# A change to a kernel

A Trainium2 kernel in raw Bass. Each change is traced through the code before it is run; then its result is given, and at the end why.

## The inputs

From the reference program:

~~~python
kernel_name = 'mk_vit_tower_cls_d1_tok_img512_r4_df463e'
~~~

The reference program's inputs, by name, type and shape:

~~~text
x: float32 [16, 1, 128, 128]
cls_tok: float32 [1, 1, 128]
L0_tok_W1_w: float32 [128, 256]
L0_tok_W1_b: float32 [128]
L0_tok_W1_sw: float32 [128, 256]
L0_tok_W1_sb: float32 [128]
L0_tok_W2_w: float32 [128, 256]
L0_tok_W2_b: float32 [128]
L0_tok_W2_sw: float32 [128, 256]
L0_tok_W2_sb: float32 [128]
L0_tok_W3_w: float32 [128, 128]
L0_tok_W3_b: float32 [128]
L0_tok_eps_in1: float32 [256]
L0_tok_eps_out1: float32 [128]
L0_tok_eps_in2: float32 [256]
L0_tok_eps_out2: float32 [128]
L0_attn_w_qkv: float32 [128, 384]
L0_attn_w_out: float32 [128, 128]
L0_attn_b_out: float32 [128]
L0_attn_norm_g: float32 [1, 8, 1, 1]
L0_attn_norm_b: float32 [1, 8, 1, 1]
L0_ffn_router_w: float32 [128, 8]
L0_ffn_w1: float32 [8, 128, 512]
L0_ffn_b1: float32 [8, 512]
L0_ffn_w2: float32 [8, 512, 128]
L0_ffn_b2: float32 [8, 128]
L0_ffn_gamma: float32 [8, 128]
L0_ffn_beta: float32 [8, 128]
~~~

## The kernel

This version passes the check below. Parts that the changes do not touch are left out, as marked.

~~~python
# ... lines 1 to 3 stand in the diff
from concourse import mybir
F32 = mybir.dt.float32
I32 = mybir.dt.int32
U32 = mybir.dt.uint32
ALU = mybir.AluOpType
ACT = mybir.ActivationFunctionType
AX = mybir.AxisListType
P = 128
IMAGES, SIDE, PATCH = 16, 128, 16
GRID = SIDE // PATCH
PATCHES = GRID * GRID
TOKENS = IMAGES * PATCHES
FEATURES = PATCH * PATCH
HALVES = FEATURES // P
TILES = TOKENS // P
CLS = TILES // 2
NT = TILES + 1
BANK = 512
CHUNKS = TOKENS // BANK
CT = TILES // CHUNKS
HEADS, HD = 8, 16
HP = HEADS // 2
KEYS = PATCHES + 1
GROUPS = 4
VW = 2 * HD + 2
GT = TILES // GROUPS
GI = IMAGES // GROUPS
# ... lines 31 to 37 stand in the diff
SLOTS = (K * (TOKENS + 1) + EXPERTS * (P - 1)) // P
NOWHERE = 16384
SKIP = 1 << 20
PACK = HIDDEN + FT + 2 * P
NW, AHEAD, FIRST_ROWS, ROW_SEMS = 10, 5, 8, 16
LN1_EPS, LN2_EPS, ATT_EPS, MOE_EPS = 1e-5, 1e-5, 1e-8, 1e-6
# ... lines 44 to 48 left out
def columns(spec):
    at, found = 0, {}
# ... lines 51 to 56 left out
def vit_tower(nc, patches, noise, body, b1, w1b1, w2, gb2, out):
    ctx = ExitStack()
    with ctx:
        def sb(name, shape, dtype=F32):
            return ctx.enter_context(nc.sbuf_tensor(name, shape, dtype))
        def sem(name):
            return ctx.enter_context(nc.semaphore(name))
        rows = nc.dram_tensor("rows", (EXPERTS * SEG * P, ROW), F32, kind="Internal").ap()
# ... lines 65 to 80 left out
        D = sb("D", [P, GROUPS, HP, GI, PATCHES])
        SQ = sb("SQ", [P, GROUPS, HP, GI, PATCHES])
# ... lines 83 to 94 left out
        table_scrap = sb("table_scrap", [P, 4])
        zeros = sb("zeros", [P, P])
        h = sb("h", [P, NT, P])
# ... lines 98 to 106 stand in the diff
        kTm = sb("kTm", [P, IMAGES, 2, PATCHES])
        vb = sb("vb", [P, IMAGES, HP, VW])
# ... lines 109 to 113 left out
        after = sb("after", [P, PATCHES])
# ... lines 115 to 135 left out
        acc = sb("acc", [P, NT, P])
        x2k = sb("x2k", [P, NT, K, ROW])
        x2 = x2k[:, :, 0, 0:P]
        x2T = last_parts[:, 2 * TOKENS:3 * TOKENS]
        x2T_cls = sb("x2T_cls", [P, 1])
        blank = sb("blank", [P, SEG, ROW])
        ones = sb("ones", [P, P])
        upto = sb("upto", [P, P])
# ... lines 144 to 153 left out
        dlt = sb("dlt", [P, NT])
        ex = sb("ex", [P, NT])
        den = sb("den", [P, NT])
        hot = sb("hot", [P, K, NT, EXPERTS])
        chosen = [sb(f"chosen{c}", [P, EXPERTS, b - a]) for c, (a, b) in enumerate(ROUTED)]
        upto_tile = [sb(f"upto_tile{c}", [P, EXPERTS, b - a]) for c, (a, b) in enumerate(ROUTED)]
# ... lines 160 to 162 left out
        row_at = sb("row_at", [P, K, NT], U32)
# ... lines 164 to 173 left out
        gate_k = sb("gate_k", [P, K, NT, EXPERTS])
        gate = sb("gate", [P, NT, EXPERTS])
        gateT = sb("gateT", [P, P])
        moe_eps = sb("moe_eps", [P, 1])
# ... lines 178 to 186 stand in the diff
        D_flat = D[:, :, :, :, :].rearrange("p g h i k -> p (g h i k)")
        packed = [(D_flat, last_parts)[b % 2][:, b // 2 * PACK:(b // 2 + 1) * PACK] for b in range(NW)]
        back_sb = SQ_flat[:, 0:K * NT * P].rearrange("p (k t d) -> p k t d", k=K, d=P)
# ... lines 190 to 202 left out
        ps = ctx.enter_context(nc.psum_tensor("ps", [P, 8, BANK], F32))
# ... lines 204 to 206 left out
        def bd(name, rows=P):
            a, b = BODY_AT[name]
            return body_sb[0:rows, a:b]
# ... lines 210 to 212 left out
        ident = bd("ident")
# ... lines 214 to 218 left out
        consts_set, pow_const = sem("consts_set"), sem("pow_const")
        gate_ps, inner_ps = sem("gate_ps"), sem("inner_ps")
        gate_read, exp_done, mish_dve, gn_done, gT_done = (
# ... lines 222 to 228 stand in the diff
        neg_set, vb_zero, pick_zero, after_iota, after_set, tab_set = (
            sem("neg_set"), sem("vb_zero"), sem("pick_zero"), sem("after_iota"), sem("after_set"), sem("tab_set"))
        head_set, head_row = sem("head_set"), sem("head_row")
        scores_ps, D_done, squared, o_ps, sums_ps, vsum_ps = (
            sem("scores_ps"), sem("D_done"), sem("squared"), sem("o_ps"), sem("sums_ps"), sem("vsum_ps"))
# ... lines 234 to 240 stand in the diff
            sem("logits_ps"), sem("lg_done"), sem("topped"), sem("top_index"), sem("top_cast"))
        dlt_done, exp_gate, den_done, gate_set = sem("dlt_done"), sem("exp_gate"), sem("den_done"), sem("gate_set")
        hot_done, chosen_done, upto_done, place_ps = sem("hot_done"), sem("chosen_done"), sem("upto_done"), sem("place_ps")
# ... lines 244 to 248 left out
        zeros_set = sem("zeros_set")
        packed_up, tables_set, upto_set = sem("packed_up"), sem("tables_set"), sem("upto_set")
        dispatched, cls_dispatched = sem("dispatched"), sem("cls_dispatched")
# ... lines 252 to 254 left out
        hid_ps, hid_done = sem("hid_ps"), sem("hid_done")
        y_ps, y_done, y_stats, y_var, y_sd, y_rs, y_gain, u_done, z_done = (
# ... lines 257 to 269 stand in the diff
            if j >= ROW_SEMS:
# ... lines 271 to 281 stand in the diff
            sp.dma_start(noise_sb[:, NF0:NOISE_W], noise[:, NF0:NOISE_W]).then_inc(factors_in, 16)
            for k in range(2):
                sp.dma_start(noise_weights(noise_sb[:, 0:NF0])[:, :, k, :], noise_weights(noise[:, 0:NF0])[:, :, k, :]).then_inc(noise_in[k], 16)
                sp.dma_start(xT[:, k, :, :], patches[:, k, :, :]).then_inc(patches_in[k], 16)
            sp.dma_start(body_sb[:, :], body).then_inc(body_in, 16)
            sp.dma_start(w2_all[:, :, :, :], w2).then_inc(w2_loaded, 16)
# ... lines 288 to 314 left out
            for j in range(AHEAD, SLOTS):
                if j + FIRST_ROWS - AHEAD < SLOTS:
                    tile_j = sp.value_load(tile_of[0:1, j + FIRST_ROWS - AHEAD:j + FIRST_ROWS - AHEAD + 1],
                                           min_val=0, max_val=EXPERTS * SEG - 1)
# ... lines 319 to 334 stand in the diff
            nc.gpsimd.memset(blank[:, :, :], 0.0).then_inc(blank_set, 1)
            nc.gpsimd.iota(x2k[:, :, :, P].bitcast(U32), [[1, NT], [NT, K]], 0, K * NT).then_inc(tables_set, 1)
            nc.gpsimd.iota(upto[:, :], [[1, P]], 0, -1, allow_small_or_imprecise_dtypes=True).then_inc(upto_set, 1)
            nc.gpsimd.iota(seg_at[:, :], [[SEG * P, EXPERTS]], -NOWHERE, 0, allow_small_or_imprecise_dtypes=True).then_inc(tables_set, 1)
            nc.gpsimd.iota(thr[:, :], [[P, NT]], 0, 0, allow_small_or_imprecise_dtypes=True).then_inc(tables_set, 1)
# ... lines 340 to 364 stand in the diff
            for c in range(CHUNKS):
                at = CHUNK_AT[c]
                nc.gpsimd.tensor_tensor(hb[:, at:at + CT, :], h[:, at:at + CT, :],
                                        tab[:, :].unsqueeze(1).to_broadcast([P, CT, P]), ALU.add).then_inc(hb_done, 1)
# ... lines 369 to 389 stand in the diff
                pool.wait_ge(pack_loaded[j % NW], 16 * (j // NW + 1))
                if j >= 3:
                    pool.wait_ge(y_done, j - 2)
                nc.gpsimd.tensor_tensor(xgb[j % 3][:, :], xg[j][:, 0:P], packed[j % NW][:, HIDDEN + FT + P:PACK],
                                        ALU.add).then_inc(xgb_done, 1)
            def send(j):
                pool.wait_ge(z_done, j + 1)
                nc.gpsimd.indirect_dma_start(
                    back, bass.IndirectOffsetOnAxis(ap=xg[j][:, P:P + 1].bitcast(U32), axis=0), z[j], None,
                    bounds_check=P * K * NT - 1, oob_is_err=False).then_inc(z_sent, 16)
# ... lines 400 to 406 left out
        def _(act):
# ... lines 408 to 414 left out
            def gate_parts(c):
                sl = slice(c * BANK, (c + 1) * BANK)
                act.wait_ge(gate_ps, c + 1)
                nc.scalar.activation(e_sb[:, sl], ps[:, 2 * c, :], ACT.Exp, bias=b_noisy[:, 0:1]).then_inc(exp_done, 1)
                nc.scalar.activation(g_sb[:, sl], ps[:, 2 * c, :], ACT.Identity, bias=b_noisy[:, 0:1]
                                     ).then_inc(gate_read, 1)
            act.wait_ge(b_done, 1)
# ... lines 422 to 427 stand in the diff
            act.wait_ge(cls_ps, 1)
            nc.scalar.activation(v_cls_b[:, :], ps[:, 7, 2:3], ACT.Copy, scale=bd("b_col")).then_inc(cls_done, 1)
            nc.scalar.copy(q_cls[:, :], ps[:, 7, 1:2]).then_inc(cls_done, 1)
            act.wait_ge(cls_done, 1)
            act.wait_ge(tables_set, TABLES)
            nc.scalar.activation(v_rep[:, :], ones[:, :], ACT.Copy, scale=v_cls_b[:, 0:1]).then_inc(cls_done, 1)
# ... lines 434 to 450 left out
            def copy_v(g):
                act.wait_ge(v_ps, g + 1)
                act.wait_ge(after_set, 8)
                for a in range(2):
                    rows64 = slice(PATCHES * a, PATCHES * (a + 1))
                    nc.scalar.copy(
                        vb[rows64, g * GI:(g + 1) * GI, :, HD * a:HD * (a + 1)].rearrange("p i h d -> p (i h) d"),
                        ps[rows64, V_BANK[g], :].rearrange("p (n e d) -> p n e d", e=2, d=HD)[:, :, a, :]).then_inc(v_done, 1)
            def square(g):
                act.wait_ge(D_done, g + 1)
# ... lines 461 to 477 stand in the diff
            root(0)
            root(1)
            copy_oT(0)
# ... lines 481 to 515 stand in the diff
                load_rows(act, j, first_tiles[j])
            def units(j):
# ... lines 518 to 520 left out
                for f in range(FT):
                    act.wait_ge(hid_ps, 2 * j + f // 2 + 1)
                    nc.scalar.activation(hid[j % 2][:, f, :], ps[:, 2 + 2 * (j % 2) + f // 2, f % 2 * P:(f % 2 + 1) * P], ACT.Relu,
                                         bias=packed[j % NW][:, HIDDEN + f:HIDDEN + f + 1]).then_inc(hid_done, 1)
# ... lines 525 to 530 left out
            for j in range(SLOTS + 2):
                if j >= 2:
                    deviation(j - 2)
                if j < SLOTS:
                    units(j)
# ... lines 536 to 549 stand in the diff
            nc.vector.scalar_tensor_tensor(out=f_abs[:, :], in0=raw, scalar=-1.0, in1=raw, op0=ALU.mult, op1=ALU.max
                                           ).then_inc(f_abs_done, 1)
# ... lines 552 to 565 left out
            nc.vector.tensor_tensor(b_noisy[:, :], nz("sb"), fz("eo_col"), ALU.mult).then_inc(f_done, 1)
# ... lines 567 to 580 left out
            nc.vector.memset(acc[:, CLS, :], 0.0).then_inc(consts_set, 1)
            def stats(src, sem_done, n, tiles=LN_TILES):
                a, b = tiles[n]
                for t in range(a, b):
                    nc.vector.bn_stats(st[:, t, :], src[:, t, :]).then_inc(sem_done[0], 1)
                dve.wait_ge(sem_done[0], 1 + n * (b - a) if n else 1)
# ... lines 587 to 595 stand in the diff
            def recip_of(c):
                n, m, r = n_sb[:, c * BANK:(c + 1) * BANK], m_sb[:, c * BANK:(c + 1) * BANK], r_sb[:, c * BANK:(c + 1) * BANK]
                pair = pairs[:, :]
                nc.vector.scalar_tensor_tensor(out=pair[:, 0:2 * Q], in0=n[:, 0:2 * Q], scalar=2.0, in1=m[:, 2 * Q:4 * Q],
                                               op0=ALU.add, op1=ALU.mult).then_inc(recip_steps, 1)
# ... lines 601 to 615 left out
            def mish_start(c):
                sl = slice(c * BANK, (c + 1) * BANK)
# ... lines 618 to 693 left out
            nc.vector.tensor_tensor(hb[0:1, CLS, :], bd("cls", 1), bd("bout", 1), ALU.add).then_inc(consts_set, 1)
            heads = body_sb[:, BODY_AT["g_tab"][0]:BODY_AT["b_tab"][1]].rearrange("p (s h) -> p s h", s=2)
            for a in range(2):
                nc.vector.tensor_scalar(gb_tmp[:, :, :, a], heads, ident[:, PATCHES * a:PATCHES * a + 1], None, ALU.mult
                                        ).then_inc(head_set, 1)
            nc.vector.tensor_tensor(posb[:, :], bd("pos"), bd("b3"), ALU.add).then_inc(consts_set, 1)
# ... lines 700 to 708 stand in the diff
            nc.vector.tensor_tensor(acc[0:1, CLS, :], ps[0:1, 7, P:2 * P], hb[0:1, CLS, :], ALU.add).then_inc(acc_done, 1)
            dve.wait_ge(after_set, 8)
            nc.vector.scalar_tensor_tensor(out=tab[:, :], in0=ps[:, 7, P:2 * P], scalar=n_col[:, 0:1], in1=bd("bout"),
                                           op0=ALU.mult, op1=ALU.add).then_inc(tab_set, 1)
# ... lines 713 to 718 left out
            def residual_sums(g):
                at = GROUP_AT[g]
                dve.wait_ge(hb_done, g // 2 + 1)
                dve.wait_ge(proj_ps, g + 2)
                nc.vector.tensor_tensor(acc[:, at:at + GT, :], ps[:, 6 + g % 2, GT * P:2 * GT * P].rearrange("p (t d) -> p t d", d=P),
                                        hb[:, at:at + GT, :], ALU.add).then_inc(acc_done, 1)
# ... lines 725 to 744 stand in the diff
                nc.vector.tensor_tensor(dlt[:, a:b], top[:, a:b, 1], top[:, a:b, 0], ALU.subtract).then_inc(dlt_done, 1)
                for t in range(a, b):
                    nc.vector.max_index(top_at[:, t, :], top[:, t, :], lg[:, t, :]).then_inc(top_index, 1)
                dve.wait_ge(top_index, b)
                nc.vector.tensor_copy(top_atf[:, a:b, :], top_at[:, a:b, 0:K]).then_inc(top_cast, 1)
            def rank_tables(c):
                a, b = ROUTED[c]
                n = b - a
                dve.wait_ge(top_cast, c + 1)
                for k in range(K):
# ... lines 755 to 761 stand in the diff
                nc.vector.tensor_tensor(chosen[c][:, :, :].rearrange("p e t -> p t e"), hot[:, 0, a:b, :], hot[:, 1, a:b, :], ALU.add
                                        ).then_inc(chosen_done, 1)
                dve.wait_ge(chosen_done, c + 1)
                nc.vector.tensor_tensor_scan(upto_tile[c][:, :, :].rearrange("p e t -> p (e t)"), keep[c][:, :, :].rearrange("p e t -> p (e t)"),
                                             chosen[c][:, :, :].rearrange("p e t -> p (e t)"), 0.0, ALU.mult, ALU.add
                                             ).then_inc(upto_done, 1)
            def gates(c):
                a, b = ROUTED[c]
                dve.wait_ge(exp_gate, c + 1)
                nc.vector.tensor_scalar(den[:, a:b], ex[:, a:b], 1.0, None, ALU.add).then_inc(den_done, 1)
                dve.wait_ge(den_done, 2 * c + 1)
                nc.vector.reciprocal(x2k[:, a:b, 0, P + 1], den[:, a:b]).then_inc(den_done, 1)
                dve.wait_ge(den_done, 2 * c + 2)
                nc.vector.tensor_tensor(x2k[:, a:b, 1, P + 1], ex[:, a:b], x2k[:, a:b, 0, P + 1], ALU.mult).then_inc(gate_set, 1)
            def places(c):
                a, b = ROUTED[c]
                n = b - a
                dve.wait_ge(place_ps, c + 1)
                nc.vector.tensor_tensor(place[:, a:b, :], ps[:, RANK_BANK[c], 0:EXPERTS * n].rearrange("p (e t) -> p t e", t=n),
                                        seg_at[:, :].unsqueeze(1).to_broadcast([P, n, EXPERTS]), ALU.add).then_inc(place_done, 1)
                dve.wait_ge(place_done, c + 1)
                nc.vector.tensor_tensor(hot_place[:, :, a:b, :], hot[:, :, a:b, :],
                                        place[:, a:b, :].unsqueeze(1).to_broadcast([P, K, n, EXPERTS]), ALU.mult
                                        ).then_inc(place_k_done, 1)
                dve.wait_ge(place_k_done, 2 * c + 1)
                nc.vector.tensor_reduce(place_k[:, :, a:b], hot_place[:, :, a:b, :], AX.X, ALU.add).then_inc(place_k_done, 1)
                dve.wait_ge(place_k_done, 2 * c + 2)
                nc.vector.tensor_scalar(row_at[:, :, a:b], place_k[:, :, a:b], float(NOWHERE), None, ALU.add).then_inc(row_at_done, 1)
# ... lines 790 to 796 stand in the diff
                nc.vector.tensor_reduce(tiles_of[:, :], over[:, :, :], AX.X, ALU.add).then_inc(count_steps, 1)
                step(2)
                nc.vector.tensor_tensor_scan(tiles_upto[:, :], ones[:, 0:EXPERTS], tiles_of[:, :], 0.0, ALU.mult, ALU.add
                                             ).then_inc(count_steps, 1)
                nc.vector.tensor_scalar(spare[:, :], tiles_of[:, :], -1.0, float(SEG), ALU.mult, ALU.add).then_inc(count_steps, 1)
# ... lines 802 to 812 left out
                nc.vector.tensor_reduce(tile_f[:, :], skipped[:, :, :], AX.X, ALU.add).then_inc(count_steps, 1)
                step(8)
                nc.vector.tensor_tensor(tile_f[:, :], tile_f[:, :], slot[:, :], ALU.add).then_inc(count_steps, 1)
# ... lines 816 to 850 stand in the diff
                                        x2k[:, :, k, P + 1:P + 2].to_broadcast([P, NT, EXPERTS]), ALU.mult).then_inc(gate_k_done, 1)
            dve.wait_ge(gate_k_done, 2)
            nc.vector.tensor_tensor(gate[:, :, :], gate_k[:, 0, :, :], gate_k[:, 1, :, :], ALU.add).then_inc(gates_done, 1)
            dve.wait_ge(beta_ps, 1)
            for c in range(CHUNKS):
                at = CHUNK_AT[c]
# ... lines 857 to 883 left out
            for j in range(SLOTS + 2):
# ... lines 885 to 887 left out
                    statistics(j - 2)
# ... lines 889 to 899 stand in the diff
            mm = nc.tensor.matmul
            def project(c, k, done):
                for half in range(HALVES):
                    last = mm(ps[:, 2 * c + k, :], w_noisy[:, 2 * k + half, :], xT[:, c, half, :],
                              start=(half == 0), stop=(half == HALVES - 1))
                last.then_inc(done, 1)
# ... lines 906 to 916 left out
            def keep_warm(n, bank):
                for _ in range(n):
                    mm(ps[:, bank, 0:P], zeros[:, :], zeros[:, :], start=True, stop=True)
# ... lines 920 to 934 left out
            def embed(c):
                pe.wait_ge(body_in, 16)
                pe.wait_ge(gT_done, 2 * (c + 1))
                for t in range(CT * c, CT * (c + 1)):
                    last = mm(ps[:, 4 + c, (t % CT) * P:(t % CT + 1) * P], gT[:, t * P:(t + 1) * P], bd("w3T"),
                              start=True, stop=True)
# ... lines 941 to 947 stand in the diff
                    pe.wait_ge(xn_done, t + 2)
                    last = nc.tensor.transpose(ps[:, XN_BANK[c], (t % CT) * P:(t % CT + 1) * P], xn[:, CHUNK_AT[c] + t % CT, :], ident)
                last.then_inc(xnT_ps, 1)
            def q_and_k(c):
                pe.wait_ge(xnT_done, c + 2)
                pe.wait_ge(*[(gT_done, 2), (D_done, 2)][c])
# ... lines 954 to 956 left out
            def values(g):
# ... lines 958 to 963 left out
                for i in range(GI):
                    last = mm(ps[:, V_BANK[g], i * P:(i + 1) * P],
                              xsT[:, GI * g + i, :, :].rearrange("p a r -> p (a r)"), bd("wv"), start=True, stop=True)
                last.then_inc(v_ps, 1)
            def scores(g):
# ... lines 969 to 976 left out
                for i in range(GI):
                    n = GI * g + i
                    for h_ in range(HP):
                        rows = slice(32 * h_, 32 * (h_ + 1))
                        last = mm(ps[:, h_, i * PATCHES:(i + 1) * PATCHES], kTm[rows, n, :, :], qT[rows, n, :],
                                  start=True, stop=True)
                last.then_inc(scores_ps, 1)
            def sum_values(g):
                pe.wait_ge(after_set, 8)
# ... lines 986 to 991 stand in the diff
                              vb[:, n, :, 0:2 * HD], start=True, stop=True)
                last.then_inc(vsum_ps, 1)
            def weigh(g):
                pe.wait_ge(D_done, g + 1)
# ... lines 996 to 1001 stand in the diff
                    n = GI * g + i
                    for h_ in range(HP):
                        at = (i // 2 * HP + h_) * VW
                        last = mm(ps[PATCHES * (i % 2):PATCHES * (i % 2 + 1), 4 + g % 2, at:at + VW], D[:, g, h_, i, :], vb[:, n, h_, :],
                                  start=True, stop=True)
                last.then_inc(o_ps, 1)
            def sum_squares(g):
                pe.wait_ge(squared, g + 1)
                for i in range(GI):
                    for h_ in range(HP):
                        at = GT * HP * VW + (i // 2 * HP + h_) * 2
                        last = mm(ps[PATCHES * (i % 2):PATCHES * (i % 2 + 1), 4 + g % 2, at:at + 2], SQ[:, g, h_, i, :], pick[:, :],
                                  start=True, stop=True)
                last.then_inc(sums_ps, 1)
            def turn_mixed(g):
                pe.wait_ge(mixed_done, g + 1)
                for t in range(GT):
                    last = nc.tensor.transpose(ps[:, 4 + g % 2, (GT + t) * P:(GT + t + 1) * P], mixed[g % 2][:, t, :], ident)
                last.then_inc(oT_ps, 1)
            def output(g):
                pe.wait_ge(oT_done, g + 1)
                for t in range(GT):
# ... lines 1024 to 1029 stand in the diff
            keep_warm(KEEP_WARM[1], 6)
            turn_norm(0)
# ... lines 1032 to 1048 left out
            output(0)
            turn_mixed(1)
# ... lines 1051 to 1107 stand in the diff
            pe.wait_ge(gateT_done, 1)
            pe.wait_ge(beta_sel_done, 1)
            for c in range(CHUNKS):
                mm(ps[:, [1, 2][c], :], gateT[0:E1, :], beta_sel[0:E1, CHUNK_AT[c]:CHUNK_AT[c] + CT, :].rearrange("p t d -> p (t d)"),
                   start=True, stop=True)
            mm(ps[0:1, 5, 0:P], gateT[0:E1, 0:1], beta_sel[0:E1, CLS, :], start=True, stop=True).then_inc(beta_ps, 1)
# ... lines 1114 to 1118 left out
            def first_product(j):
# ... lines 1120 to 1123 left out
                for f in range(FT):
                    last = mm(ps[:, 2 + 2 * (j % 2) + f // 2, f % 2 * P:(f % 2 + 1) * P], packed[j % NW][:, f * P:(f + 1) * P],
# ... lines 1126 to 1128 left out
            def second_product(j):
# ... lines 1130 to 1132 left out
                for f in range(FT):
                    pe.wait_ge(hid_done, FT * j + f + 1)
                    last = mm(ps[:, 6 + j % 2, 0:P], hid[j % 2][:, f, :],
# ... lines 1136 to 1190 left out
        return np.repeat(vec.reshape(HP, 2).T, PATCHES, axis=0)
# ... lines 1192 to 1197 left out
        router=a["L0_ffn_router_w"], g_tab=head_table(norm_g), b_tab=head_table(norm_b),
# ... lines 1199 to 1215 left out
~~~

## The check

Each version is built for the chip and then run in the instruction-level simulator with its race detector on. The run must end, and the outputs must be finite and agree with the reference within bounds. A version can fail by a data race, a semaphore race, a deadlock, NaN or inf, wrong values, a read of memory that it has not written, or a refusal by the build. The simulator fills memory that was never written with NaN and refuses most reads of bytes that still belong to an earlier tile. The race detector takes semaphore waits and drains, with what follows from them, as order. Queue order serves between TensorE's matmuls and transposes, except in the row-tile case below; on another engine it does not order a compute instruction's write after an earlier compute instruction's read, whatever the distance. It also counts as data races, when nothing orders them, two engines on one PSUM bank and 32-partition quadrant, reads included; two matmuls from different row tiles of one tiling mode into one bank and quadrant; and two Pool instructions in which different Q7 cores both read or both write the same 16 partitions, the cores being counted from each operand's start partition. A wait on an engine's compute instruction covers its earlier compute instructions. Most reads of SBUF or PSUM bytes last written under another tensor's name are refused, padding included.

## Change 1, to the kernel above

~~~diff
--- before.py
+++ after.py
@@ -1,3 +1,4 @@
+import math
 from contextlib import ExitStack
 import numpy as np
 import concourse.bass as bass
@@ -31,7 +32,12 @@
 EXPERTS, HIDDEN = 8, 512
 FT = HIDDEN // P
 CHUNK_AT = [0, CLS + 1]
-ROUTED = [(0, CLS + 1), (CLS + 1, NT)]
+ROUTED = [(0, CLS + 1), (CLS + 1, CLS + 1 + CT // 2), (CLS + 1 + CT // 2, NT)]
+PARTS = len(ROUTED)
+PART_AT, PART_T = [0, CLS + 1, CLS + 1 + CT // 2], [CT, CT // 2, CT // 2]
+PATCH_TILE = [0, CT, CT + CT // 2]
+PIECES = [(0, 2), (2, CLS + 1), (CLS + 1, CLS + 3), (CLS + 3, NT)]
+PIECE_AT = [0, 2, CLS + 1, CLS + 3]
 K = 2
 SEG = NT
 ROW = P + 2
@@ -98,9 +104,10 @@
         hb = sb("hb", [P, NT, P])
         st = sb("st", [P, NT, 6])
         mv = sb("mv", [P, NT, 2])
-        ve = sb("ve", [P, NT])
+        ln_dev = sb("ln_dev", [P, NT])
         rstd = sb("rstd", [P, NT])
-        minus_half = sb("minus_half", [P, NT])
+        e_base = sb("e_base", [P, NT])
+        ln_eps = sb("ln_eps", [P, 2])
         xn = sb("xn", [P, NT, P])
         xsT = sb("xsT", [P, IMAGES, 2, PATCHES])
         qT = sb("qT", [P, IMAGES, PATCHES])
@@ -178,9 +185,9 @@
         w2_all = sb("w2_all", [P, EXPERTS, FT, P])
         V_BANK = [6, 7, 2, 3]
         Q_BANK, K_BANK, XN_BANK = [0, 0], [1, 1], [6, 5]
-        WARM, KEEP_WARM, REWARM = 16, [10, 4, 6], 32
-        TABLES = 8
-        X2_BANK, LG_BANK, RANK_BANK, COUNT_BANK, GATE_BANK = [0, 3], [1, 5], [2, 4], 6, 7
+        WARM, KEEP_WARM, REWARM = 16, [6, 4, 6, 4, 3], 32
+        TABLES = 6 + PARTS
+        X2_BANK, LG_BANK, RANK_BANK, COUNT_BANK, GATE_BANK = [5, 0, 4], [7, 1, 5], [2, 3, 6], 0, 7
         LN_TILES = [(CLS, CLS + 1), (0, CT), (CLS + 1, NT)]
         GROUP_AT = [CHUNK_AT[g // 2] + GT * (g % 2) for g in range(GROUPS)]
         LN2_TILES = [(CLS, CLS + 1)] + [(a, a + GT) for a in GROUP_AT]
@@ -222,7 +229,7 @@
             sem("gate_read"), sem("exp_done"), sem("mish_dve"), sem("gn_done"), sem("gT_done"))
         recip_steps = sem("recip_steps")
         h_ps, h_done, hb_done = sem("h_ps"), sem("h_done"), sem("hb_done")
-        ln_stats, ln_ve, ln_rstd = sem("ln_stats"), sem("ln_ve"), sem("ln_rstd")
+        ln_stats, ln_sd, ln_rstd = sem("ln_stats"), sem("ln_sd"), sem("ln_rstd")
         xn_done, xnT_ps, xnT_done = sem("xn_done"), sem("xnT_ps"), sem("xnT_done")
         q_ps, k_ps, v_ps, cls_ps = sem("q_ps"), sem("k_ps"), sem("v_ps"), sem("cls_ps")
         q_done, k_done, v_done, cls_done = sem("q_done"), sem("k_done"), sem("v_done"), sem("cls_done")
@@ -234,7 +241,7 @@
         head_steps, ss_done, sd_done, mixed_done, oT_ps, oT_done = (
             sem("head_steps"), sem("ss_done"), sem("sd_done"), sem("mixed_done"), sem("oT_ps"), sem("oT_done"))
         proj_ps, acc_done = sem("proj_ps"), sem("acc_done")
-        ln2_stats, ln2_ve, ln2_rstd, x2_done = sem("ln2_stats"), sem("ln2_ve"), sem("ln2_rstd"), sem("x2_done")
+        ln2_stats, ln2_sd, ln2_rstd, x2_done = sem("ln2_stats"), sem("ln2_sd"), sem("ln2_rstd"), sem("x2_done")
         x2T_ps, x2T_done = sem("x2T_ps"), sem("x2T_done")
         x2T_cls_done, x2_twice = sem("x2T_cls_done"), sem("x2_twice")
         logits_ps, lg_done, topped, top_index, top_cast = (
@@ -257,13 +264,13 @@
             sem("y_ps"), sem("y_done"), sem("y_stats"), sem("y_var"), sem("y_sd"), sem("y_rs"), sem("y_gain"),
             sem("u_done"), sem("z_done"))
         z_sent = sem("z_sent")
-        back_in, first_added, both_added, stored = [sem("back_in0"), sem("back_in1")], sem("first_added"), sem("both_added"), sem("stored")
+        back_in, first_added, both_added, stored = [sem(f"back_in{n}") for n in range(len(PIECES))], sem("first_added"), sem("both_added"), sem("stored")
         bn1_done, bn2_done = sem("bn1_done"), sem("bn2_done")
         def noise_weights(x):
             return x.rearrange("p (s k n) -> p s k n", s=2, k=2)
-        def store_stripe(queue, c, b):
-            queue.dma_start(out[2 * CT * c + b:2 * CT * (c + 1):2, 1:KEYS, :].rearrange("t r d -> r t d"),
-                            acc[PATCHES * b:PATCHES * (b + 1), CHUNK_AT[c]:CHUNK_AT[c] + CT, :]).then_inc(stored, 16)
+        def store_stripe(queue, n, b):
+            queue.dma_start(out[4 * n + b:4 * (n + 1):2, 1:KEYS, :].rearrange("t r d -> r t d"),
+                            acc[PATCHES * b:PATCHES * (b + 1), PIECE_AT[n]:PIECE_AT[n] + 2, :]).then_inc(stored, 16)
         def load_rows(queue, j, tile_j):
             queue.wait_ge(cls_dispatched, 16 * K)
             queue.wait_ge(dispatched, 16 * K * TILES)
@@ -271,11 +278,11 @@
                 queue.wait_ge(xg_loaded[j % ROW_SEMS], 16)
             queue.dma_start(xg[j][:, :], rows.rearrange("(t p) d -> t p d", p=P)[bass.ds(tile_j, 1), :, :]
                             .rearrange("a p d -> (a p) d")).then_inc(xg_loaded[j % ROW_SEMS], 16)
-        def load_back(queue, c):
-            a, b = ROUTED[c]
+        def load_back(queue, n):
+            a, b = PIECES[n]
             queue.wait_ge(z_sent, 16 * SLOTS)
             queue.dma_start(back_sb[:, :, a:b, :], back.rearrange("(p k t) d -> p k t d", k=K, t=NT)[:, :, a:b, :]
-                            ).then_inc(back_in[c], 16)
+                            ).then_inc(back_in[n], 16)
         block = ctx.enter_context(nc.Block())
         @block.sync
         def _(sp):
@@ -319,16 +326,17 @@
                     load_rows(sp, j + FIRST_ROWS - AHEAD, tile_j)
                 load_pack(j)
             load_back(sp, 0)
-            sp.wait_ge(both_added, 1)
-            store_stripe(sp, 0, 0)
-            sp.dma_start(out[:, 0:1, :].rearrange("t r d -> r t d"),
-                         acc[0:1, CLS:CLS + 1, :].to_broadcast([1, IMAGES, P])).then_inc(stored, 16)
-            sp.wait_ge(both_added, 2)
-            store_stripe(sp, 1, 0)
-            sp.wait_ge(stored, 16 * (2 * CHUNKS + 1))
+            load_back(sp, 2)
+            for n in range(len(PIECES)):
+                sp.wait_ge(both_added, n + 1)
+                store_stripe(sp, n, 0)
+                if n == 1:
+                    sp.dma_start(out[:, 0:1, :].rearrange("t r d -> r t d"),
+                                 acc[0:1, CLS:CLS + 1, :].to_broadcast([1, IMAGES, P])).then_inc(stored, 16)
+            sp.wait_ge(stored, 16 * (2 * len(PIECES) + 1))
         @block.gpsimd
         def _(pool):
-            nc.gpsimd.memset(minus_half[:, :], -0.5).then_inc(pow_const, 1)
+            nc.gpsimd.memset(e_base[:, :], math.e).then_inc(pow_const, 1)
             nc.gpsimd.iota(after_raw[:, :], [[1, PATCHES]], 0, -1, allow_small_or_imprecise_dtypes=True).then_inc(after_iota, 1)
             nc.gpsimd.iota(n_raw[:, :], [[0, 1]], 2, 1, allow_small_or_imprecise_dtypes=True).then_inc(after_iota, 1)
             nc.gpsimd.memset(vb[:, :, :, :], 0.0).then_inc(vb_zero, 1)
@@ -340,25 +348,15 @@
             nc.gpsimd.iota(slot[:, :], [[1, SLOTS]], 0, 0, allow_small_or_imprecise_dtypes=True).then_inc(tables_set, 1)
             nc.gpsimd.iota(iota[:, :, :], [[0, NT], [1, EXPERTS]], 0, 0, allow_small_or_imprecise_dtypes=True).then_inc(upto_set, 1)
             nc.gpsimd.memset(ones[:, :], 1.0).then_inc(tables_set, 1)
-            for c in range(CHUNKS):
+            for c in range(PARTS):
                 nc.gpsimd.memset(keep[c][:, :, :], 1.0).then_inc(upto_set, 1)
-            pool.wait_ge(upto_set, 4)
+            pool.wait_ge(upto_set, 2 + PARTS)
             nc.gpsimd.tensor_scalar(upto[:, :], upto[:, :], 0.0, -1.0, ALU.is_gt, ALU.add).then_inc(tables_set, 1)
-            for c in range(CHUNKS):
+            for c in range(PARTS):
                 nc.gpsimd.memset(keep[c][:, :, 0:1], 0.0).then_inc(tables_set, 1)
             pool.wait_ge(blank_set, 1)
             nc.gpsimd.memset(blank[:, :, P:P + 1].bitcast(U32), SKIP).then_inc(blank_set, 1)
             pool.wait_ge(pow_const, 1)
-            def ln_power(stats, ve_sem, out_sem, eps, n, tiles=LN_TILES):
-                a, b = tiles[n]
-                pool.wait_ge(stats, n + 1)
-                nc.gpsimd.tensor_scalar(ve[:, a:b], mv[:, a:b, 1], eps, None, ALU.add).then_inc(ve_sem, 1)
-                pool.wait_ge(ve_sem, n + 1)
-                nc.gpsimd.tensor_tensor(rstd[:, a:b], ve[:, a:b], minus_half[:, a:b], ALU.pow).then_inc(out_sem, 1)
-            ln_power(ln_stats, ln_ve, ln_rstd, LN1_EPS, 0)
-            ln_power(ln_stats, ln_ve, ln_rstd, LN1_EPS, 1)
-            ln_power(ln2_stats, ln2_ve, ln2_rstd, LN2_EPS, 0)
-            ln_power(ln_stats, ln_ve, ln_rstd, LN1_EPS, 2)
             pool.wait_ge(tab_set, 1)
             pool.wait_ge(h_done, 2)
             pool.wait_ge(xn_done, NT)
@@ -369,21 +367,31 @@
             nc.gpsimd.tensor_tensor(beta_sel[0:E1, :, :], bd("beta_rep", E1).unsqueeze(1).to_broadcast([E1, NT, P]),
                                     bd("sel", E1).unsqueeze(2).to_broadcast([E1, NT, P]), ALU.mult
                                     ).then_inc(beta_sel_done, 1)
-            for g in range(GROUPS):
-                ln_power(ln2_stats, ln2_ve, ln2_rstd, LN2_EPS, g + 1, LN2_TILES)
-            def dispatch(c):
+            def exp_gates(c):
+                a, b = ROUTED[c]
+                pool.wait_ge(dlt_done, c + 1)
+                nc.gpsimd.tensor_tensor(ex[:, a:b], e_base[:, a:b], dlt[:, a:b], ALU.pow).then_inc(exp_gate, 1)
+            def dispatch(t, c):
                 pool.wait_ge(row_at_done, c + 1)
                 pool.wait_ge(gate_set, c + 1)
                 pool.wait_ge(x2_twice, c + 1)
-                for t in range(CHUNK_AT[c], CHUNK_AT[c] + CT):
-                    for k in range(K):
-                        nc.gpsimd.indirect_dma_start(
-                            rows, bass.IndirectOffsetOnAxis(ap=row_at[:, k, t:t + 1], axis=0), x2k[:, t, k, :], None,
-                            bounds_check=EXPERTS * SEG * P - 1, oob_is_err=False).then_inc(dispatched, 16)
+                for k in range(K):
+                    nc.gpsimd.indirect_dma_start(
+                        rows, bass.IndirectOffsetOnAxis(ap=row_at[:, k, t:t + 1], axis=0), x2k[:, t, k, :], None,
+                        bounds_check=EXPERTS * SEG * P - 1, oob_is_err=False).then_inc(dispatched, 16)
             pool.wait_ge(rows_blank, 16 * EXPERTS)
             pool.wait_ge(tables_set, TABLES)
-            dispatch(0)
-            dispatch(1)
+            exp_gates(0)
+            dispatch(0, 0)
+            dispatch(1, 0)
+            dispatch(2, 0)
+            exp_gates(1)
+            dispatch(3, 0)
+            dispatch(CLS + 1, 1)
+            exp_gates(2)
+            dispatch(CLS + 2, 1)
+            dispatch(CLS + 3, 2)
+            dispatch(CLS + 4, 2)
             pool.wait_ge(back_blank, 16)
             def with_bias(j):
                 pool.wait_ge(xg_loaded[j % ROW_SEMS], 16 * (j // ROW_SEMS + 1))
@@ -422,6 +430,17 @@
             gate_parts(0)
             gate_parts(1)
             nc.scalar.activation(table_scrap[:, 2:3], zeros[:, 0:1], ACT.Sqrt)
+            act.wait_ge(zeros_set, 5)
+            def norm_deviation(n):
+                a, b = LN_TILES[n]
+                act.wait_ge(ln_stats, n + 1)
+                nc.scalar.activation(ln_dev[:, a:b], mv[:, a:b, 1], ACT.Sqrt, bias=ln_eps[:, 0:1]).then_inc(ln_sd, 1)
+            def norm2_deviation(n):
+                a, b = LN2_TILES[n]
+                act.wait_ge(ln2_stats, n + 1)
+                nc.scalar.activation(ln_dev[:, a:b], mv[:, a:b, 1], ACT.Sqrt, bias=ln_eps[:, 1:2]).then_inc(ln2_sd, 1)
+            norm_deviation(0)
+            norm_deviation(1)
             act.wait_ge(xnT_ps, 1)
             nc.scalar.copy(xnT_cls[:, :], ps[:, 7, 0:1]).then_inc(xnT_done, 1)
             nc.scalar.activation(neg_cls[:, :], ps[:, 7, 0:1], ACT.Copy, scale=-1.0).then_inc(neg_set, 1)
@@ -461,17 +480,27 @@
                 nc.scalar.activation(SQ[:, g, :, :, :], D[:, g, :, :, :], ACT.Square).then_inc(squared, 1)
             def root(g):
                 act.wait_ge(ss_done, g + 1)
-                act.wait_ge(zeros_set, 3)
+                act.wait_ge(zeros_set, 5)
                 nc.scalar.activation(sd[:, g, :, :], ss[:, g, :, :], ACT.Sqrt, scale=bd("inv_n"), bias=att_eps[:, 0:1]
                                      ).then_inc(sd_done, 1)
             def copy_oT(g):
                 act.wait_ge(oT_ps, g + 1)
                 nc.scalar.copy(oT[:, g * GT * P:(g + 1) * GT * P], ps[:, 4 + g % 2, GT * P:2 * GT * P]).then_inc(oT_done, 1)
+            def copy_norm2(c):
+                a = PATCH_TILE[c] * P
+                act.wait_ge(x2T_ps, c + 2)
+                nc.scalar.copy(x2T[:, a:a + PART_T[c] * P], ps[:, X2_BANK[c], 0:PART_T[c] * P]).then_inc(x2T_done, 1)
+            def twice(c):
+                a, b = ROUTED[c]
+                act.wait_ge(x2_done, b)
+                nc.scalar.copy(x2k[:, a:b, 1, 0:P], x2k[:, a:b, 0, 0:P]).then_inc(x2_twice, 1)
             copy_norm(0)
             copy_q(0)
             copy_k(0)
             copy_v(0)
             copy_v(1)
+            norm2_deviation(0)
+            norm_deviation(2)
             square(0)
             copy_norm(1)
             square(1)
@@ -481,35 +510,28 @@
             copy_q(1)
             copy_k(1)
             copy_oT(1)
+            norm2_deviation(1)
             copy_v(2)
             copy_v(3)
+            norm2_deviation(2)
             square(2)
+            act.wait_ge(x2T_ps, 1)
+            nc.scalar.copy(x2T_cls[:, :], ps[:, LG_BANK[0], BANK - 1:BANK]).then_inc(x2T_cls_done, 1)
+            copy_norm2(0)
             square(3)
+            twice(0)
             root(2)
             copy_oT(2)
             root(3)
-            def copy_norm2(c):
-                sl = slice(c * BANK, (c + 1) * BANK)
-                act.wait_ge(x2T_ps, c + 2)
-                nc.scalar.copy(x2T[:, sl], ps[:, X2_BANK[c], :]).then_inc(x2T_done, 1)
-                a, b = ROUTED[c]
-                nc.scalar.copy(x2k[:, a:b, 1, 0:P], x2k[:, a:b, 0, 0:P]).then_inc(x2_twice, 1)
-            def exp_gates(c):
-                a, b = ROUTED[c]
-                act.wait_ge(dlt_done, c + 1)
-                nc.scalar.activation(ex[:, a:b], dlt[:, a:b], ACT.Exp).then_inc(exp_gate, 1)
-            nc.scalar.activation(table_scrap[:, 3:4], zeros[:, 0:1], ACT.Exp)
-            act.wait_ge(x2T_ps, 1)
-            nc.scalar.copy(x2T_cls[:, :], ps[:, LG_BANK[0], BANK - 1:BANK]).then_inc(x2T_cls_done, 1)
-            copy_norm2(0)
+            norm2_deviation(3)
             copy_oT(3)
-            exp_gates(0)
             copy_norm2(1)
-            exp_gates(1)
+            norm2_deviation(4)
+            twice(1)
+            copy_norm2(2)
+            twice(2)
             act.wait_ge(gateT_ps, 1)
             nc.scalar.copy(gateT[0:E1, :], ps[0:E1, GATE_BANK, 0:P]).then_inc(gateT_done, 1)
-            nc.scalar.activation(table_scrap[:, 2:3], zeros[:, 0:1], ACT.Sqrt)
-            act.wait_ge(zeros_set, 3)
             act.wait_ge(slots_done, 2)
             first_tiles = [act.value_load(tile_of[0:1, j:j + 1], min_val=0, max_val=EXPERTS * SEG - 1) for j in range(FIRST_ROWS)]
             for j in range(FIRST_ROWS):
@@ -536,14 +558,17 @@
                 if j >= 2:
                     scaled(j - 2)
             load_back(act, 1)
-            for c in range(CHUNKS):
-                act.wait_ge(both_added, c + 1)
-                store_stripe(act, c, 1)
+            load_back(act, 3)
+            for n in range(len(PIECES)):
+                act.wait_ge(both_added, n + 1)
+                store_stripe(act, n, 1)
         @block.vector
         def _(dve):
             nc.vector.memset(zeros[:, :], 0.0).then_inc(zeros_set, 1)
             nc.vector.memset(moe_eps[:, :], MOE_EPS).then_inc(zeros_set, 1)
             nc.vector.memset(att_eps[:, :], ATT_EPS).then_inc(zeros_set, 1)
+            nc.vector.memset(ln_eps[:, 0:1], LN1_EPS).then_inc(zeros_set, 1)
+            nc.vector.memset(ln_eps[:, 1:2], LN2_EPS).then_inc(zeros_set, 1)
             nc.vector.memset(pick[:, :], 0.0).then_inc(pick_zero, 1)
             dve.wait_ge(factors_in, 16)
             raw = noise_sb[:, NF0:NF1]
@@ -587,9 +612,12 @@
                 for t in range(a, b):
                     last = nc.vector.bn_aggr(mv[:, t, :], st[:, t, :])
                 last.then_inc(sem_done[1], 1)
-            def normalise(dst, src, rstd_sem, out_sem, n, tiles=LN_TILES):
+            def normalise(dst, src, sd_sem, rstd_sem, out_sem, n, tiles=LN_TILES):
+                a, b = tiles[n]
+                dve.wait_ge(sd_sem, n + 1)
+                nc.vector.reciprocal(rstd[:, a:b], ln_dev[:, a:b]).then_inc(rstd_sem, 1)
                 dve.wait_ge(rstd_sem, n + 1)
-                for t in range(*tiles[n]):
+                for t in range(a, b):
                     nc.vector.tensor_scalar(dst[:, t, :], src[:, t, :], mv[:, t, 0:1], rstd[:, t:t + 1],
                                             ALU.subtract, ALU.mult).then_inc(out_sem, 1)
             Q = BANK // 4
@@ -700,9 +728,9 @@
             dve.wait_ge(consts_set, 5)
             stats(h, (bn1_done, ln_stats), 0)
             embed(0)
-            normalise(xn, h, ln_rstd, xn_done, 0)
+            normalise(xn, h, ln_sd, ln_rstd, xn_done, 0)
+            normalise(xn, h, ln_sd, ln_rstd, xn_done, 1)
             mish_start(1)
-            normalise(xn, h, ln_rstd, xn_done, 1)
             recip_of(1)
             mish_end(1)
             dve.wait_ge(proj_ps, 1)
@@ -725,20 +753,20 @@
                 dve.wait_ge(acc_done, g + 2)
                 stats(acc, (bn2_done, ln2_stats), g + 1, LN2_TILES)
             def normalise_group(g):
-                normalise(x2, acc, ln2_rstd, x2_done, g + 1, LN2_TILES)
+                normalise(x2, acc, ln2_sd, ln2_rstd, x2_done, g + 1, LN2_TILES)
             def choose(c):
                 a, b = ROUTED[c]
                 n = b - a
                 dve.wait_ge(logits_ps, c + 1)
                 dve.wait_ge(tables_set, TABLES)
-                lo, hi = CHUNK_AT[c], CHUNK_AT[c] + CT
+                lo, hi = PART_AT[c], PART_AT[c] + PART_T[c]
                 nc.vector.tensor_copy(lg[:, lo:hi, :], ps[:, LG_BANK[c], lo * EXPERTS:hi * EXPERTS].rearrange("p (t e) -> p t e", e=EXPERTS)
                                       ).then_inc(lg_done, 1)
                 if c == 0:
                     nc.vector.tensor_copy(lg[:, CLS, :], slot[:, 0:EXPERTS]).then_inc(lg_done, 1)
                     dve.wait_ge(lg_done, 2)
                     nc.vector.tensor_copy(lg[0:1, CLS, :], ps[0:1, LG_BANK[c], CLS * EXPERTS:(CLS + 1) * EXPERTS]).then_inc(lg_done, 1)
-                dve.wait_ge(lg_done, [3, 4][c])
+                dve.wait_ge(lg_done, 3 + c)
                 for t in range(a, b):
                     nc.vector.max(top[:, t, :], lg[:, t, :]).then_inc(topped, 1)
                 dve.wait_ge(topped, b)
@@ -755,7 +783,7 @@
                     nc.vector.tensor_tensor(hot[:, k, a:b, :], iota[:, a:b, :],
                                             top_atf[:, a:b, k:k + 1].to_broadcast([P, n, EXPERTS]), ALU.is_equal
                                             ).then_inc(hot_done, 1)
-                dve.wait_ge(hot_done, [2, 5][c])
+                dve.wait_ge(hot_done, [2, 5, 7][c])
                 if c == 0:
                     nc.vector.tensor_scalar(hot[:, :, CLS, :], hot[:, :, CLS, :], ident[:, 0:1], None, ALU.mult).then_inc(hot_done, 1)
                     dve.wait_ge(hot_done, 3)
@@ -790,7 +818,7 @@
             def slot_tiles():
                 def step(n):
                     dve.wait_ge(count_steps, n)
-                dve.wait_ge(place_ps, 3)
+                dve.wait_ge(place_ps, PARTS + 1)
                 nc.vector.tensor_tensor(over[:, :, :], ps[:, COUNT_BANK, 0:EXPERTS].unsqueeze(2).to_broadcast([P, EXPERTS, NT]),
                                         thr[:, :].unsqueeze(1).to_broadcast([P, EXPERTS, NT]), ALU.is_gt).then_inc(count_steps, 1)
                 step(1)
@@ -816,35 +844,39 @@
                 step(9)
                 nc.vector.tensor_scalar(tile_of[:, 0:SLOTS], tile_f[:, :], float(EXPERTS * SEG - 1), None, ALU.min).then_inc(slots_done, 1)
             evict(0)
-            normalise(x2, acc, ln2_rstd, x2_done, 0)
-            normalise(xn, h, ln_rstd, xn_done, 2)
+            normalise(x2, acc, ln2_sd, ln2_rstd, x2_done, 0)
+            normalise(xn, h, ln_sd, ln_rstd, xn_done, 2)
             evict(1)
             head_sums(0)
             mix(0)
             head_sums(1)
             mix(1)
             residual_sums(0)
+            normalise_group(0)
             residual_sums(1)
             evict(2)
-            normalise_group(0)
             normalise_group(1)
             evict(3)
+            choose(0)
             head_sums(2)
+            rank_tables(0)
             mix(2)
+            gates(0)
             head_sums(3)
+            places(0)
             residual_sums(2)
             mix(3)
             normalise_group(2)
-            choose(0)
             residual_sums(3)
-            rank_tables(0)
-            gates(0)
+            choose(1)
             normalise_group(3)
-            places(0)
-            choose(1)
             rank_tables(1)
             gates(1)
             places(1)
+            choose(2)
+            rank_tables(2)
+            places(2)
+            gates(2)
             slot_tiles()
             for k in range(K):
                 nc.vector.tensor_tensor(gate_k[:, k, :, :], hot[:, k, :, :],
@@ -889,11 +921,10 @@
                 if j >= 2:
                     weighted(j - 2)
             dve.wait_ge(base_done, 3)
-            for c in range(CHUNKS):
-                a, b = ROUTED[c]
-                dve.wait_ge(back_in[c], 16)
+            for n, (a, b) in enumerate(PIECES):
+                dve.wait_ge(back_in[n], 16)
                 nc.vector.tensor_tensor(acc[:, a:b, :], acc[:, a:b, :], back_sb[:, 0, a:b, :], ALU.add).then_inc(first_added, 1)
-                dve.wait_ge(first_added, c + 1)
+                dve.wait_ge(first_added, n + 1)
                 nc.vector.tensor_tensor(acc[:, a:b, :], acc[:, a:b, :], back_sb[:, 1, a:b, :], ALU.add).then_inc(both_added, 1)
         @block.tensor
         def _(pe):
@@ -941,7 +972,7 @@
                 last.then_inc(h_ps, 1)
             def cls_column():
                 pe.wait_ge(x2_done, 1)
-                pe.wait_ge(D_done, GROUPS)
+                pe.wait_ge(acc_done, 3)
                 nc.tensor.transpose(ps[:, LG_BANK[0], BANK - 1:BANK], x2[0:1, CLS, :], ident[0:1, 0:1]).then_inc(x2T_ps, 1)
             def turn_norm(c):
                 for t in range(CT * c, CT * (c + 1)):
@@ -986,6 +1017,8 @@
                 pe.wait_ge(v_done, 2 * (g + 1))
                 if g >= 2:
                     pe.wait_ge(acc_done, g)
+                if g == 3:
+                    pe.wait_ge(lg_done, 3)
                 for i in range(GI):
                     n = GI * g + i
                     last = mm(ps[PATCHES * (i % 2):PATCHES * (i % 2 + 1), 6 + g % 2, i // 2 * P:(i // 2 + 1) * P], after[:, :],
@@ -996,6 +1029,8 @@
                 pe.wait_ge(v_done, 2 * (g + 1))
                 if g == 1:
                     pe.wait_ge(xnT_done, 3)
+                if g == 3:
+                    pe.wait_ge(x2T_done, 1)
                 if g >= 2:
                     pe.wait_ge(oT_done, g - 1)
                 for i in range(GI):
@@ -1024,6 +1059,41 @@
                     last = mm(ps[:, 6 + g % 2, (GT + t) * P:(GT + t + 1) * P], oT[:, (g * GT + t) * P:(g * GT + t + 1) * P], bd("wout"),
                               start=True, stop=True)
                 last.then_inc(proj_ps, 1)
+            def turn_norm2(c):
+                if c == 0:
+                    pe.wait_ge(oT_done, 2)
+                else:
+                    pe.wait_ge(D_done, GROUPS)
+                for i in range(PART_T[c]):
+                    t = PART_AT[c] + i
+                    pe.wait_ge(x2_done, PATCH_TILE[c] + i + 2)
+                    last = nc.tensor.transpose(ps[:, X2_BANK[c], i * P:(i + 1) * P], x2[:, t, :], ident)
+                last.then_inc(x2T_ps, 1)
+            def route(c):
+                pe.wait_ge(x2T_done, c + 1)
+                pe.wait_ge(x2T_cls_done, 1)
+                for i in range(PART_T[c]):
+                    t = PART_AT[c] + i
+                    at = (PATCH_TILE[c] + i) * P
+                    last = mm(ps[:, LG_BANK[c], t * EXPERTS:(t + 1) * EXPERTS], x2T[:, at:at + P], bd("router"), start=True, stop=True)
+                if c == 0:
+                    last = mm(ps[0:1, LG_BANK[c], CLS * EXPERTS:(CLS + 1) * EXPERTS], x2T_cls[:, :], bd("router"), start=True, stop=True)
+                last.then_inc(logits_ps, 1)
+            def rank(c):
+                a, b = ROUTED[c]
+                pe.wait_ge(tables_set, TABLES)
+                n = b - a
+                to = ps[:, RANK_BANK[c], 0:EXPERTS * n]
+                if c == 0:
+                    pe.wait_ge(D_done, GROUPS)
+                for p in range(c):
+                    pe.wait_ge(upto_done, p + 1)
+                    mm(to, ones[:, :], upto_tile[p][:, :, ROUTED[p][1] - ROUTED[p][0] - 1:ROUTED[p][1] - ROUTED[p][0]].to_broadcast([P, EXPERTS, n]),
+                       start=(p == 0), stop=False)
+                pe.wait_ge(chosen_done, c + 1)
+                mm(to, upto[:, :], chosen[c][:, :, :].rearrange("p e t -> p (e t)"), start=(c == 0), stop=False)
+                pe.wait_ge(upto_done, c + 1)
+                mm(to, ones[:, :], upto_tile[c][:, :, :].rearrange("p e t -> p (e t)"), start=False, stop=True).then_inc(place_ps, 1)
             embed(0)
             keep_warm(KEEP_WARM[0], 6)
             class_token()
@@ -1051,57 +1121,33 @@
             values(2)
             values(3)
             output(1)
+            keep_warm(KEEP_WARM[3], 4)
             scores(2)
+            sum_values(2)
+            keep_warm(KEEP_WARM[4], 4)
             scores(3)
-            sum_values(2)
+            cls_column()
+            turn_norm2(0)
             weigh(2)
+            route(0)
             sum_squares(2)
             sum_values(3)
             weigh(3)
+            rank(0)
             sum_squares(3)
             turn_mixed(2)
             output(2)
-            cls_column()
-            def turn_norm2(c):
-                pe.wait_ge(D_done, GROUPS)
-                for t in range(CT * c, CT * (c + 1)):
-                    pe.wait_ge(x2_done, t + 2)
-                    last = nc.tensor.transpose(ps[:, X2_BANK[c], (t % CT) * P:(t % CT + 1) * P], x2[:, CHUNK_AT[c] + t % CT, :], ident)
-                last.then_inc(x2T_ps, 1)
-            def route(c):
-                pe.wait_ge(x2T_done, c + 1)
-                pe.wait_ge(x2T_cls_done, 1)
-                for i in range(CT):
-                    t = CHUNK_AT[c] + i
-                    last = mm(ps[:, LG_BANK[c], t * EXPERTS:(t + 1) * EXPERTS], x2T[:, (CT * c + i) * P:(CT * c + i + 1) * P], bd("router"),
-                              start=True, stop=True)
-                if c == 0:
-                    last = mm(ps[0:1, LG_BANK[c], CLS * EXPERTS:(CLS + 1) * EXPERTS], x2T_cls[:, :], bd("router"), start=True, stop=True)
-                last.then_inc(logits_ps, 1)
-            def rank(c):
-                a, b = ROUTED[c]
-                pe.wait_ge(tables_set, TABLES)
-                n = b - a
-                to = ps[:, RANK_BANK[c], 0:EXPERTS * n]
-                if c == 1:
-                    pe.wait_ge(upto_done, 1)
-                    mm(to, ones[:, :], upto_tile[0][:, :, CLS:CLS + 1].to_broadcast([P, EXPERTS, n]), start=True, stop=False)
-                pe.wait_ge(chosen_done, c + 1)
-                mm(to, upto[:, :], chosen[c][:, :, :].rearrange("p e t -> p (e t)"), start=(c == 0), stop=False)
-                pe.wait_ge(upto_done, c + 1)
-                mm(to, ones[:, :], upto_tile[c][:, :, :].rearrange("p e t -> p (e t)"), start=False, stop=True).then_inc(place_ps, 1)
-            turn_norm2(0)
-            route(0)
             turn_mixed(3)
+            turn_norm2(1)
             output(3)
-            rank(0)
-            turn_norm2(1)
             route(1)
+            turn_norm2(2)
             rank(1)
-            pe.wait_ge(acc_done, GROUPS + 1)
-            for c in range(2):
+            route(2)
+            rank(2)
+            for c in range(PARTS):
                 last = mm(ps[:, COUNT_BANK, 0:EXPERTS], ones[:, :], upto_tile[c][:, :, ROUTED[c][1] - ROUTED[c][0] - 1],
-                          start=(c == 0), stop=(c == 1))
+                          start=(c == 0), stop=(c == PARTS - 1))
             last.then_inc(place_ps, 1)
             pe.wait_ge(gates_done, 1)
             nc.tensor.transpose(ps[0:E1, GATE_BANK, 0:P], gate[:, :, :].rearrange("p t e -> p (t e)"), ident).then_inc(gateT_ps, 1)
~~~

### Trace

1. Hunks in order.
 - Constants: `ROUTED` = (0,5),(5,7),(7,9). `PARTS`=3, `PART_AT`=[0,5,7], `PART_T`=[4,2,2], `PATCH_TILE`=[0,4,6], `PIECES`=(0,2),(2,5),(5,7),(7,9).
 - Buffers: `ln_dev`, `e_base`, `ln_eps` replace `ve`, `minus_half`.
 - Banks: X2 [5,0,4], LG [7,1,5], RANK [2,3,6], COUNT 0, GATE 7; `TABLES`=9.
 - Semaphores: `ln_sd`, `ln2_sd`, four `back_in`.
 - SP and ACT tails: four pieces.
 - Pool: LN powers go, `exp_gates` comes, dispatch is per tile.
 - ACT: deviations by Sqrt; `copy_norm2` and `twice` split and moved.
 - DVE: reciprocal in `normalise`, new order, three parts.
 - PE: new order, new bank waits, extra `keep_warm`.

2. Counts. `tables_set`: x2k iota, seg_at, thr, slot, ones give 5; upto 6; three `keep` columns 9 = `TABLES`. `upto_set` before the Pool wait: upto, iota, three keeps = 5 = `2 + PARTS`. `zeros_set` reaches 5, all from DVE. `lg_done`: 3 after part 0, then 4, 5 = `3 + c`. `hot_done`: 2, masked to 3, then 5, 7. `place_ps`: 3 ranks plus the count = `PARTS + 1`. The `keep` declaration is left out; `chosen` and `upto_tile` follow `ROUTED`.

3. LN path. `norm_deviation(n)` waits `ln_stats` n+1 and writes `ln_dev[:, a:b]`; DVE waits `ln_sd` n+1, writes `rstd` by `reciprocal`, and waits `rstd_sem` n+1 before using it. Is `mv` overwritten while ACT reads it? `stats(acc, ...)` for a tile follows that tile's first `normalise` on DVE, which waited `ln_sd`. Does the second LN overwrite `ln_dev` or `rstd` under a reader? `norm2_deviation` waits `ln2_stats`, raised by a `bn_aggr` later than the first reciprocal. The second reciprocal waits `ln2_sd`, which follows that same `bn_aggr`, and so the old `rstd` reads. `ln_eps` is written before `act.wait_ge(zeros_set, 5)`. For a constant row the root is sqrt(eps), so the reciprocal stays finite.

4. Early order. DVE now normalises LN tiles 1 before `mish_start(1)`. It needs `ln_sd` 2, which ACT gives after `gate_parts(1)`, before the class-token copies. The call of `stats` for n=1 is left out; in the earlier code it had to precede `normalise` 1, and the printed block leaves `embed(0)` or the body of `mish_start`. The latter's name speaks against it, but that line is unseen. Similarly `normalise(x2, ..., 0)` on DVE now needs ACT past `copy_v(1)`, hence PE `values(1)`; the PE position of `values(1)` against `turn_norm(1)` is in left-out lines. The ACT order copy_v(1), square(0), copy_norm(1) fits values first.

5. Middle order, searched for a cycle. ACT `norm2_deviation(1)` waits for `stats` of `residual_sums(0)`, which needs `output(0)` and `mix(1)`; `copy_oT(0)` and `root(1)` stand earlier on ACT. DVE then `normalise_group(0)` and `residual_sums(1)` (`output(1)`, needing `copy_oT(1)`, earlier). `norm2_deviation(2)` follows `copy_v(3)`, so `scores(2)` is not held by it. `evict(2)`, `normalise_group(1)`, `evict(3)` bring `x2_done` to 5; `turn_norm2(0)` waits up to 0+3+2 = 5, after `scores(3)`. No DVE item there needs a later PE item.

6. Part 0 against attention. PE: cls_column, turn_norm2(0), weigh(2), route(0), sum_squares(2), sum_values(3). The last waits `lg_done` 3 from `choose(0)`, which needs `logits_ps` 1 from route(0), already ahead. `weigh(3)` waits `x2T_done` 1; ACT `copy_norm2(0)` comes before `square(3)`. `rank(0)` needs `rank_tables(0)`, which sits on DVE after `head_sums(2)`, whose producers precede it on PE. `gates(0)` needs Pool `exp_gates(0)`, waiting `dlt_done` 1. `places(0)` follows `head_sums(3)`, whose `sum_squares(3)` comes after rank(0) on PE and needs `square(3)`. Then turn_mixed(2) with mix(2), output(2) with copy_oT(2). This drains.

7. Last parts. `turn_norm2(1)` waits `x2_done` 6, 7 (`normalise_group(2)`), then output(3), route(1), `turn_norm2(2)` at 8, 9. DVE `choose(1)` precedes `normalise_group(3)` and needs route(1), which stands before turn_norm2(2). ACT `norm2_deviation(4)` follows copy_norm2(1). Pool `exp_gates(1)` comes after dispatch(2,0), whose waits are part 0's; `exp_gates(2)` after a part-1 dispatch whose `gate_set` 2 and `row_at_done` 2 precede `gates(2)` on DVE. No cycle.

8. PSUM banks; the page on PSUM raises a collision for any two engines on one bank and quadrant. Bank 5: turn_norm2(0) waits `oT_done` 2, the ACT read of bank 5; weigh(3) waits `x2T_done` 1; route(2) comes after output(3), which waited `oT_done` 4. Bank 7: cls_column waits `acc_done` 3 (class, groups 0 and 1), so the read of 7 by `residual_sums(1)` is over; route(0) waits `x2T_cls_done`; sum_values(3) waits `lg_done` 3. Bank 0: turn_norm2(1) waits `D_done` 4; the count follows route(1), which waited `x2T_done` 2.

9. Bank 4: `keep_warm` after output(1) follows output(0)'s wait on `oT_done` 1; turn_norm2(2) follows output(2), which waited `oT_done` 3. Banks 1, 2, 3 are free from `D_done` 4. Bank 6 is the sharp one: `pe.wait_ge(acc_done, GROUPS + 1)` is gone, and rank(2) writes 6, read by `residual_sums(2)`. Is that read ordered? turn_norm2(1) waits `x2_done` 7 from `normalise_group(2)`, later on DVE than that read, and a wait covers earlier instructions. Bank 7 for the gate waits `gates_done`, past `residual_sums(3)`.

10. Rank sums. c=2: p=0 with start, p=1 without, then `upto` and `ones` without; one group in one bank. The broadcast column is the last, index 4 of 5 or 1 of 2. Counting adds all three parts, start only at c=0.

11. Gate and dispatch. `ex` = e to `dlt`, both SBUF on Pool, an op the earlier code ran there; `e_base` is behind `pow_const`. Dispatched tiles are 0–3, 5, 6 with c=1, 7, 8 with c=2: 16 DMAs as `load_rows` expects. `twice(c)` waits `x2_done` 5, 7, 9, matching the running count. `gates(2)` writes weights that `gate_k` reads; the `count_steps` waits inside `slot_tiles` lie between and cover it.

12. `x2T` lies in `last_parts`, written earlier than before. Its other tenants, but for `packed`, are defined in left-out lines. The row loads depend on `tile_of` and the packs on `expert_of`, hence both on the last `place_ps`, after all routing reads.

13. Tail. Piece n stores images 4n+b and 4n+b+2 from tiles `PIECE_AT[n]` and the next: n=2 gives images 8–11, tiles 5, 6; n=3 gives 12–15, tiles 7, 8. The class row is stored after `both_added` 2, piece (2,5). `stored`: 4+1+4 = 9 = 2·4+1. Each `back_in` has one DMA.

14. Nothing printed fails. The riskiest access is rank(2) in bank 6, closed by `pe.wait_ge(x2_done, PATCH_TILE[c] + i + 2)`. What remains open is unseen order around `values(1)` and `last_parts`. The forecast is a pass.

Verdict before the run: it passes the check (chance of passing: 82 in 100).

### Result

The version passed the check. It also gave the right result on a Trainium2 chip.

## Why change 1 passed

A near version failed with a data race:

~~~text
PsumBankConflict: PSUM bank conflict (core 0): Activation READ(ps) and the earlier PE WRITE(ps) both use PSUM bank 7, partitions 0-31, and nothing orders them: the earlier instruction is PE instruction #241 and engine Activation is only synchronized with PE instructions through #240.
Prior Instruction I-2745 :  PE Matmult wait:S[acc_done]>=3 out=[dt.float32@ps_set+4095:[[4096, 128], [1, 1]]] in=[dt.float32@body_sb_set+384:[[1504, 1], [1, 1]], dt.float32@x2k_set+1040:[[2340, 1], [1, 128]]] start_tensor_calc=True stop_tensor_calc=True is_transpose=True tile_size=(32, 128) tile_position=(0, 0)  update:S[x2T_ps]++1
[cut]
~~~

From that version to this one:

~~~diff
--- before.py
+++ after.py
@@ -1127,6 +1127,6 @@
             keep_warm(KEEP_WARM[4], 4)
             scores(3)
+            cls_column()
             turn_norm2(0)
-            cls_column()
             weigh(2)
             route(0)
~~~

The tightest spot is a shared counter. Both `cls_column` and `turn_norm2(0)` end in `.then_inc(x2T_ps, 1)`, and ACT takes the class column from bank 7 (`LG_BANK[0]`) after `act.wait_ge(x2T_ps, 1)`, then the part-0 tiles after `act.wait_ge(x2T_ps, c + 2)`. The counts match only if `cls_column` is first in the PE queue. The printed order `cls_column()`, `turn_norm2(0)` does that, and TensorE matmuls complete in program order, as the Trainium skill's TensorE page states. Count 1 therefore means the class transpose is done.

In the near version `turn_norm2(0)` came first, so its increment met the wait for 1. The message agrees: ACT was synchronized through #240, while #241, the transpose with `wait:S[acc_done]>=3` and `x2T_ps` update, writes bank 7. #240 is likely the last transpose of `turn_norm2(0)`.

The rule comes from the message and the skill's PSUM page: two engines on one bank and quadrant must be ordered, or a chip raises `PSUM_COLLISION` when the two accesses overlap in time. The near version was not run on a chip; there ACT could also have copied bank 7 before the class column landed.

The other bank reuses are ordered by waits too, some by their own, such as `pe.wait_ge(acc_done, 3)` for bank 7, some by waits earlier in the PE queue.

The trace in hindsight. The forecast was right. Step 8 decided most of it, through the bank reuse, with step 6 giving the PE order. The recount agrees: `TABLES` 9, `x2_done` 5, 7 and 9, `stored` 9, 16 dispatch DMAs.

The gap is `x2T_ps`: step 6 lists `cls_column` before `turn_norm2(0)`, but no step asks which increment meets ACT's wait for 1. Step 8 orders only the reuse of bank 7 around that read. Step 14 named `rank(2)` in bank 6 as riskiest, while the near run failed at bank 7.

Step 4 rested on left-out lines for `values(1)` and the `stats` call, and step 12 for `last_parts`. The pass settles these for the check, and the chip run gave the right result.

To carry over. When a change moves producers that increment one shared semaphore, match each waiter's count to the producer that supplies it in the new queue order, and check that the count cannot be met before the bytes it guards are written.
